# Hybrid image block: four-direction selective scan, convolution, spectral, attention and feed-forward layers

A Trainium2 kernel in Tile, and a series of changes to it. Each change is traced through the code, then its result is given.

The kernel runs four images of 96 channels through a four-direction selective scan, a convolution block, a spectral layer, an attention-like layer and FP8 feed-forward layers. The scan is the main loop: `scans` walks 12 units for each chunk, with GpSimd forming inputs, ScalarE decays, VectorE the recurrences and TensorE the sums. All other work is written as generators grouped in `Stage` objects, and `advance` steps them between scan units within the `room` of each engine and the three "mm" PSUM banks. Results pass between stages through DRAM images; stores are queued by `later` and traced by `flush`, and `fill` starts no new stream while a store is queued. `need` forces stages forward when the scan is about to load a chunk that is not yet traced.

## The inputs

The reference program's inputs, by name, type and shape:

~~~text
x: float32 [4, 96, 64, 64]
L0_conv_Win: float32 [192, 96]
L0_conv_conv_w: float32 [192, 1, 3, 3]
L0_conv_conv_b: float32 [192]
L0_conv_sel_w: float32 [4, 38, 192]
L0_conv_dt_w: float32 [4, 192, 6]
L0_conv_dt_b: float32 [4, 192]
L0_conv_A_logs: float32 [768, 16]
L0_conv_Ds: float32 [768]
L0_conv_ln_g: float32 [192]
L0_conv_ln_b: float32 [192]
L0_conv_Wout: float32 [96, 192]
L1_conv_w1: float32 [576, 96]
L1_conv_g1: float32 [576]
L1_conv_b1: float32 [576]
L1_conv_m1: float32 [576]
L1_conv_v1: float32 [576]
L1_conv_wd: float32 [576, 1, 3, 3]
L1_conv_gd: float32 [576]
L1_conv_bd: float32 [576]
L1_conv_md: float32 [576]
L1_conv_vd: float32 [576]
L1_conv_w2: float32 [96, 576]
L1_conv_g2: float32 [96]
L1_conv_b2: float32 [96]
L1_conv_m2: float32 [96]
L1_conv_v2: float32 [96]
L2_attn_w1: float32 [192, 96]
L2_attn_bn1_gamma: float32 [192]
L2_attn_bn1_beta: float32 [192]
L2_attn_bn1_mean: float32 [192]
L2_attn_bn1_var: float32 [192]
L2_attn_r: float32 [192, 192]
L2_attn_i: float32 [192, 192]
L2_attn_rb: float32 [192]
L2_attn_ib: float32 [192]
L2_attn_w2: float32 [96, 192]
L2_attn_bn2_gamma: float32 [96]
L2_attn_bn2_beta: float32 [96]
L2_attn_bn2_mean: float32 [96]
L2_attn_bn2_var: float32 [96]
L2_ffn_W1: float32 [384, 96]
L2_ffn_b1: float32 [384]
L2_ffn_W2: float32 [96, 384]
L2_ffn_b2: float32 [96]
L3_attn_Wqkv: float32 [96, 288]
L3_attn_bqkv: float32 [288]
L3_attn_Wff: float32 [96, 96]
L3_attn_bff: float32 [96]
L3_ffn_W1: float32 [384, 96]
L3_ffn_b1: float32 [384]
L3_ffn_W2: float32 [96, 384]
L3_ffn_b2: float32 [96]
~~~

## The kernel

This version passes the check below. Parts that the changes do not touch are left out, as marked.

~~~python
from contextlib import ExitStack, nullcontext
import numpy as np
import concourse.bass as bass
import concourse.tile as tile
from concourse import mybir
from concourse._compat import with_exitstack
F32 = mybir.dt.float32
F16 = mybir.dt.float16
F8 = mybir.dt.float8e5
AF = mybir.ActivationFunctionType
ALU = mybir.AluOpType
AX = mybir.AxisListType
PSUM = bass.MemoryType.PSUM
B, C, H, W = 4, 96, 64, 64
L = H * W
K, NS, R, DI = 4, 16, 6, 192
NE = R + 2 * NS
HID, NT1 = 576, 5
FF = 4 * C
CH = 512
NCH = L // CH
RPC = CH // W
NTOK = L // 128
NI, NJ = DI // 32, NS // 4
ROWB = 256
KORDER = (0, 1, 3, 2)
SCAN = {"rep_d": 3, "rep_g": 3, "rep_BC": 5, "db": 3, "hs": 2, "hc": 4}
POOL_C = (1, 3, 6, 8, 10)
TMP, IN = 9, 4
PC = NI * NJ // 2
PAIRS = K * NCH * PC
WORK = {"weights": 30.0, "turn": 40.0, "norm": 15.0, "none": 0.0, "front": 450.0, "conv": 100.0,
        "spectral": 110.0, "layer_2": 180.0, "product": 2.0, "layer_3": 130.0}
SHARE = {"pe": (2.2, 3.0), "act": (1.6, 1.9), "dve": (0.7, 1.6)}
NQ, NG, NPAIR = 4, HID // 32, H // 2
COLS = [
    ("convb_a", 1), ("convb_b", 1), ("ds_a", 4), ("ds_b", 4), ("one", 1),
    ("lng_a", 1), ("lng_b", 1), ("lnb_a", 1), ("lnb_b", 1),
    ("gd", 5), ("bd", 5), ("md", 5), ("vd", 5),
    ("g2", 1), ("b2", 1), ("m2", 1), ("v2", 1),
# ... lines 41 to 43 left out
PREP = [("alog", 96), ("wd", 6 * NG)]
ROWS = [
    ("convw", 9 * DI), ("g1", HID), ("b1", HID), ("m1", HID), ("v1", HID), ("g2", C), ("v2", C),
    ("bn1_g", DI), ("bn1_b", DI), ("bn1_m", DI), ("bn1_v", DI), ("bn2_g", C), ("bn2_v", C),
    ("rd", DI), ("id", DI),
]
CST = [
# ... lines 51 to 53 left out
def _offsets(fields):
    at, out = 0, {}
    for name, n in fields:
        out[name] = slice(at, at + n)
        at += n
    return out, at
COL, NCOL = _offsets(COLS)
PRE, NPRE = _offsets(PREP)
ROW, NROW = _offsets(ROWS)
CS, NCS = _offsets(CST)
@with_exitstack
def hybrid_kernel(ctx: ExitStack, tc: tile.TileContext, a: dict):
    pe, ac, dv = ((lambda us, banks=0, ind=False, e=e: (e, us, banks, ind)) for e in ("pe", "act", "dve"))
    wait = lambda n: ("wait", n, 0, False)
    nc = tc.nc
# ... lines 69 to 72 left out
    pool = lambda name, bufs=1, **kw: ctx.enter_context(tc.tile_pool(name=name, bufs=bufs, **kw))
# ... lines 74 to 77 left out
    BANKS = {"mm": 3, "y": 1}
    alone, halves = [], []
    def turns(of):
        of.append(of.pop(0))
        return of[-1]
    def bank(tag="mm", turn=True):
        if alone and tag == "mm" and turn:
            tag = turns(alone)
        if tag == "da":
            if not halves:
                t = bank_pair()
                halves.extend([t[:, 1], t[:, 0]])
            return halves.pop()
        if tag == "mm":
            held_banks[0] += 1
        return psum.tile([128, CH], F32, name=f"ps_{tag}", tag=tag, bufs=BANKS[tag])
    held_banks = [0]
    def free(n=1):
        held_banks[0] -= n
    def bank_pair():
        return psum.tile([128, 2, CH], F32, name="ps_da", tag="da", bufs=2)
    tc.keep_in_program_order(nc.scalar.preload_act_table_set("natural_log_exp_and_others"))
    eps = small.tile([128, 1], F32, name="eps")
    nc.gpsimd.memset(eps, 1e-5)
    cols = small.tile([128, NCOL], F32, name="cols")
    cst = small.tile([128, NCS], F32, name="cst")
    def const(name, rows=slice(0, 128)):
        return cst[rows, CS[name]]
    def col(name, i=0, rows=slice(0, 128)):
        at = COL[name].start + i
        return cols[rows, at : at + 1]
    def load_row(out, name):
        load(out, a["rows"][:, ROW[name]].partition_broadcast(out.shape[0]))
        return out
    def rsqrt(out, var):
        act(out, var, AF.Ln, bias=eps[: out.shape[0]])
        act(out, out, AF.Exp, scale=-0.5)
    def batch_norm(s, t, g, b, m, v):
        yield ac(0.4)
        rsqrt(s, v)
        yield dv(0.3)
        nc.vector.tensor_mul(s, s, g)
        nc.vector.tensor_mul(t, m, s)
        nc.vector.tensor_sub(t, b, t)
    sp = pool("scan", bufs=2)
    bp = pool("beside", bufs=2)
    xp = small.tile([128, H + 2, W + 2], F32, name="xp")
    nc.gpsimd.memset(xp, 0.0)
    nc.gpsimd.memset(xp[C : C + 1], 1.0)
    xn = xp[:, 1 : H + 1, 1 : W + 1]
    def xn_rows(c, rows=128):
        return xn[:rows, c * RPC : (c + 1) * RPC, :]
    def big(name):
        return bp.tile([128, 6144], F32, name=name, tag="big", bufs=2)
    def pair(tag):
        return sp.tile([128, 2, CH], F32, name=tag, tag=tag, bufs=SCAN[tag])
    spare = []
    def tmp(name, shape=(128, CH), dtype=F32):
        if alone and dtype == F32:
            tag = turns(spare)
            if tag in SCAN:
                return pair(tag)[:, 0, : shape[1]]
        return bp.tile(list(shape), dtype, name=name, tag="tmp", bufs=TMP)
    def arrival(name):
        return bp.tile([128, CH], F32, name=name, tag="in", bufs=IN)
    def images(name, shape, zero=None, sets=2):
        out = []
        for i in range(sets):
            t = dram1.tile(shape, F32, name=f"{name}{i}")
            if zero is not None:
                zero(t)
            out.append(t)
        return out
    d_delta = [images(f"delta{k}_", [NCH, DI, CH]) for k in range(K)]
    d_du = [images(f"du{k}_", [NCH, DI, CH]) for k in range(K)]
    d_bc = [images(f"bc{k}_", [NCH, 2 * NS, CH]) for k in range(K)]
    d_y = [images(f"y{k}_", [NCH, 256, CH]) for k in range(K)]
    d_yt = images("yt_", [NCH, DI, CH])
    d_skip = images("skip_", [NCH, DI, CH], sets=3)
    d_x1 = images("x1_", [128, H + 2, W + 2], lambda t: store(t, a["padded"]))
    d_x2, d_half, d_x4 = (images(n, [C, L]) for n in ("x2_", "half_", "x4_"))
    def chunk(c):
        return slice(c * CH, (c + 1) * CH)
    def split(t):
        return t.rearrange("p (a b) -> p a b", a=RPC)
    def view(t, o, c):
        if o == 0:
            return split(t[:, chunk(c)])
        return t.rearrange("p (h w) -> p w h", h=H)[:, c * RPC : (c + 1) * RPC, :]
    ident16 = small.tile([C, C], F16, name="ident16")
    sel = small.tile([128, 2, 2, 128], F32, name="sel")
    dtw = small.tile([128, K, DI], F32, name="dtw")
    taps = small.tile([128, 9, DI], F32, name="taps")
    aneg = small.tile([128, 96], F32, name="aneg")
    ds_a = small.tile([128, 1], F32, name="ds_a")
    ds_b = small.tile([64, 1], F32, name="ds_b")
    w1 = small.tile([128, HID], F32, name="w1")
    w2 = small.tile([128, NT1 + 1, C], F32, name="w2")
    wkv = small.tile([128, 2 * C], F32, name="wkv")
    wq = small.tile([C, C + 1], F32, name="wq")
    wff = small.tile([C, C], F32, name="wff")
    wa1 = small.tile([128, DI], F32, name="wa1")
    wa2 = small.tile([128, 2, C], F32, name="wa2")
    wout_bias = small.tile([C, 1], F32, name="wout_bias")
    wc_a = small.tile([128, C], F32, name="wc_a")
    wc_b = small.tile([128, C], F32, name="wc_b")
    rdid = small.tile([128, DI], F32, name="rdid")
    rib = small.tile([128, DI], F32, name="rib")
    m2 = small.tile([128, C], F32, name="m2")
    sd, td = (small.tile([128, NT1], F32, name=n) for n in ("sd", "td"))
    t2, ta2 = (small.tile([C, 1], F32, name=n) for n in ("t2", "ta2"))
    diags = dram1.tile([128, 6 * NG, 32], F32, name="diags")
    ffn = [(small.tile([128, FF], F8, name=f"w1q{n}"), small.tile([128, 3, C], F8, name=f"w2q{n}"),
            small.tile([128, 4], F32, name=f"bq{n}")) for n in range(2)]
    def scratch(t):
        at = 0
        def take(parts, *shape):
            nonlocal at
            n = int(np.prod(shape))
            at += n
            out = t[:parts, at - n : at]
            return out if len(shape) == 1 else out.rearrange("p (a b) -> p a b", b=shape[1])
        return take
# ... lines 201 to 217 left out
    def later_weights():
# ... lines 219 to 314 left out
        for n, (w1f, w2f), (wq1, wq2, bq) in zip(("f2", "f3"), floats, ffn):
            yield dv(1.5)
            b8 = bp.tile([128, 4], F8, name="b8", bufs=1)
# ... lines 318 to 323 left out
    to_store = []
    def later(out, t):
        to_store.append((out, t))
    def flush():
        while to_store:
            store(*to_store.pop(0))
    def ahead(n, first, items):
        items, got = list(items), []
        for i, item in enumerate(items):
            while len(got) < min(i + 1 + n, len(items)):
                got.append(first(items[len(got)]))
            yield item, got[i]
    def group_norm(b):
        def fetch(c):
            t = (tmp if b == 0 else arrival)("x")[:C]
            load(t, a["x"][b][:, chunk(c)])
            return t
        st = bp.tile([C, NCH, nc.vector.BN_STATS_DIM], F32, name="gn_st", bufs=1)
# ... lines 342 to 354 left out
        mv = bp.tile([C, 2], F32, name="gn_mv", bufs=1)
# ... lines 356 to 358 left out
        gm = bp.tile([C, 4], F32, name="gn_g", bufs=1)
# ... lines 360 to 381 left out
    def input_conv(u, c, done):
        ua, ub = u
        def window(t, c):
            dy, dx = divmod(t, 3)
            return xp[:, c * RPC + dy : c * RPC + dy + RPC, dx : dx + W]
        for e in (0, 1):
            for t in range(9):
                yield pe(0.9, int(t == 0), True)
                if t == 0:
                    p = bank()
                mm(p, lhsT=taps[:, t, 0:128], rhs=window(t, c + e), start=t == 0, stop=t == 8)
            yield ac(0.6)
            act(ua[:, chunk(c + e)], p, AF.Identity, bias=col("convb_a"))
            free()
        for t in range(9):
            yield pe(0.9, int(t == 0), True)
            if t == 0:
                p = bank()
            for e in (0, 1):
                mm(p[64 * e : 64 * e + 64], lhsT=taps[:, t, 128:DI], rhs=window(t, c + e), start=t == 0, stop=t == 8)
        for e in (0, 1):
            for dup in (0, 64):
                yield ac(0.6)
                act(ub[dup : dup + 64, chunk(c + e)], p[64 * e : 64 * e + 64], AF.Identity,
                    bias=col("convb_b", rows=slice(64 * e, 64 * e + 64)))
        free()
        yield ac(4.8)
        with tc.high_priority():
            cs = slice(c * CH, (c + 2) * CH)
            act(ua[:, cs], ua[:, cs], AF.Silu)
            last = act(ub[:, cs], ub[:, cs], AF.Silu)
            with tc.issue_after(last.ins) if clock[0] < 0 else nullcontext():
                nc.scalar.preload_act_table_set("natural_log_exp_and_others")
        done.update((c, c + 1))
    def scan_inputs(b, u, o, c, done):
        i = b % 2
        while not done.issuperset([c] if o == 0 else range(NCH)):
            yield wait(1)
        ua, ub = u
        yield pe(1.8, 1)
        p = bank()
        mm(p, lhsT=sel[:, o, 0, :], rhs=view(ua, o, c), start=True, stop=False)
        mm(p, lhsT=sel[:, o, 1, :], rhs=view(ub, o, c), start=False, stop=True)
        yield ac(0.7)
        xd = tmp("xd")
        act(xd, p, AF.Identity, bias=col("one"))
        free()
        for e in (0, 1):
            later(d_bc[o + 2 * e][i][c], xd[64 * e : 64 * e + 2 * NS])
        for part in range(3):
            yield pe(0.9, 1, part > 0)
            p = bank()
            if part < 2:
                mm(p, lhsT=dtw[:, o + 2 * part, 0:128], rhs=xd, start=True, stop=True)
                at = [(slice(0, 128), o + 2 * part, slice(0, 128))]
            else:
                for e in (0, 1):
                    mm(p[64 * e : 64 * e + 64], lhsT=dtw[:, o + 2 * e, 128:DI], rhs=xd, start=True, stop=True)
                at = [(slice(64 * e, 64 * e + 64), o + 2 * e, slice(128, DI)) for e in (0, 1)]
            yield ac(0.65)
            z = tmp("z")
            act(z, p, AF.Abs)
            yield ac(0.65)
            act(z, z, AF.Exp, scale=-1.0)
            yield ac(0.65)
            act(z, z, AF.Ln, bias=1.0)
            yield dv(0.7)
            nc.vector.scalar_tensor_tensor(p, p, 0.0, z, ALU.max, ALU.add)
            yield dv(0.85)
            g = tmp("g")
            nc.vector.tensor_mul(split(g), split(p), view(ub if part == 2 else ua, o, c))
            for rows, k, ch in at:
                later(d_du[k][i][c][ch], g[rows])
            yield ac(0.6, 0, True)
            nc.scalar.copy(z, p)
            free()
            for rows, k, ch in at:
                later(d_delta[k][i][c][ch], z[rows])
        traced[b].add((o, c))
    def skip_term(b, u, c, done):
        while c not in done:
            yield wait(1)
        for t, lo, d in ((u[0], 0, ds_a), (u[1], 128, ds_b)):
            m = d.shape[0]
            yield ac(0.7)
            s = tmp("skip")
            act(s[:m], t[:m, chunk(c)], AF.Copy, scale=d)
            later(d_skip[b % 3][c][lo : lo + m], s[:m])
    def turn(b):
        im = b % 2
        while scanned[b] < 3 * NCH:
            yield wait(1)
        parts = [big("ya"), big("yb")]
        for lo in (0, 128):
            for t, k in zip(parts, (1, 3)):
                load(t[:, :L].rearrange("p (c l) -> p c l", c=NCH),
                     d_y[k][im][:, lo : lo + 128, :].rearrange("c p l -> p c l"))
            yield wait(10)
            m, weights = (128, const("ident")) if lo == 0 else (64, const("two")[:, :64])
            for c in reversed(range(NCH)):
                yield pe(1.9, 1, True)
                p = bank()[:m]
                for n, t in enumerate(parts):
                    rhs = t[:, :L].rearrange("p (w h) -> p h w", h=H)[:, c * RPC : (c + 1) * RPC, :]
                    mm(split(p), lhsT=weights, rhs=rhs, start=n == 0, stop=n == 1)
                yield ac(0.6)
                s = tmp("yrow")[:m]
                nc.scalar.copy(s, p)
                free()
                later(d_yt[im][c][lo : lo + m], s)
            yield wait(2)
    def scan_output(b, c):
        im = b % 2
        while scanned[b] < 4 * NCH - c:
            yield wait(1)
        parts = [of[c] for of in (d_skip[b % 3], d_yt[im], d_y[0][im], d_y[2][im])]
        def fetch(*of):
            s = arrival("ypart")
            at = 0
            for x in of:
                load(s[at : at + x.shape[0]], x)
                at += x.shape[0]
            return s
        y = []
        whole = [fetch(of[:128]) for of in parts[:2]]
        yield wait(3)
        yield pe(1.8, 1)
        p = bank()
        for n in range(4):
            if n == 2:
                whole += [fetch(of[:128]) for of in parts[2:]]
                yield wait(3)
                yield pe(1.8)
            mm(p, lhsT=const("ident"), rhs=whole[n], start=n == 0, stop=n == 3)
        stacked = [fetch(parts[0][128:], parts[1][128:]), fetch(parts[2][128:]), fetch(parts[3][128:])]
        yield ac(0.6)
        s = tmp("yrow")
        nc.scalar.copy(s, p)
        free()
        y.append(s)
        yield wait(2)
        yield pe(2.7, 1)
        p = bank()
        for n, s in enumerate(stacked):
            mm(p, lhsT=const("two"), rhs=s, start=n == 0, stop=n == 2)
        yield ac(0.6)
        s = tmp("yrow")
        nc.scalar.copy(s, p)
        free()
# ... lines 531 to 561 left out
        later(d_x1[im][:C, 1 + c * RPC : 1 + (c + 1) * RPC, 1 : W + 1], split(x[:C]))
    def conv_block(b):
        im = b % 2
        held = {}
        quads = [list(range(q, min(q + 4, NG))) for q in range(0, NG, 4)]
        slot = 0
        def memory():
            held["w"], held["h"] = big("wd"), big("h1")
            load(held["w"][:, : 6 * NG * 32].rearrange("p (g m) -> p g m", m=32), diags)
            ring = held["h"][:, : 8 * 8 * (W + 2)].rearrange("p (s r w) -> p s r w", s=8, r=8)
            held["wd"] = held["w"][:, : 6 * NG * 32].rearrange("p (g o x m) -> p g o x m", g=NG, o=2, x=3)
            held["ring"] = ring
            at = [(held["h"], 8 * 8 * (W + 2) + n * CH) for n in range(3)]
            at += [(held["w"], 6 * NG * 32 + 18 * (W + 2) + n * CH) for n in range(2)]
            held["spare"] = [t[:, lo : lo + CH] for t, lo in at]
            yield dv(0.3)
            for edge in (0, W + 1):
                nc.vector.memset(ring[:, :, :, edge : edge + 1], 0.0)
# ... lines 580 to 592 left out
        def rows(c):
# ... lines 594 to 636 left out
            for half in (0, 1):
                later(d_x2[im][:C, chunk(2 * c + half)], o[half][:C])
                yield from layer_norm(o[half][:C], xn_rows(2 * c + half, C), C)
        def outputs(first, last):
            for c in range(first, last - 1, -1):
                yield from scan_output(b, c)
# ... lines 643 to 649 left out
    def layer_norm(x, out, rows=128):
        yield pe(0.9, 1)
        p = bank()
        mm(p, lhsT=const("cen", slice(0, x.shape[0])), rhs=x, start=True, stop=True)
        yield ac(0.7)
        r = tmp("r")
        act(r, p, AF.Square)
        yield pe(0.9, 1)
        v = bank()
        mm(v, lhsT=const("mean"), rhs=r, start=True, stop=True)
        yield ac(1.3)
        rsqrt(r, v)
        free()
        yield dv(0.85)
        if out.dtype == F8:
            nc.vector.tensor_tensor(out, r, p, ALU.mult, saturate=False)
        else:
            nc.vector.tensor_mul(out, split(r[:rows]), split(p[:rows]))
        free()
    def feed_forward(x, weights):
        wq1, wq2, bq = weights
        xq = tmp("xq", (128, CH), F8)
        yield from layer_norm(x[:C], xq)
        hq = tmp("hq", (128, 3, CH), F8)
        for m in range(3):
            yield pe(0.5, 1, m > 0)
            p = bank()
            mm(p, lhsT=wq1[:, m * 128 : (m + 1) * 128], rhs=xq, start=True, stop=True)
            yield ac(0.65)
            acc = tmp("acc16", (128, CH), F16)
            nc.scalar.copy(acc, p)
            free()
            yield ac(0.65)
            act(acc, acc, AF.Relu, bias=bq[:, m : m + 1])
            yield ac(0.65)
            nc.scalar.activation(hq[:, m, :], acc, AF.Copy, saturate=False)
        yield pe(1.4, 1)
        p = bank()
        for m in range(3):
            mm(p[:C], lhsT=wq2[:, m, :], rhs=hq[:, m, :], start=m == 0, stop=m == 2)
        yield ac(0.65)
        acc = tmp("acc16", (128, CH), F16)
        nc.scalar.copy(acc[:C], p[:C])
        free()
        yield ac(0.65)
        act(acc[:C], acc[:C], AF.Identity, bias=bq[:C, 3:4])
        yield pe(1.4, 1)
        p = bank()
        mm(p[:C], lhsT=ident16, rhs=acc[:C], start=True, stop=False)
        mm(p[:C], lhsT=const("ident", slice(0, C))[:, :C], rhs=x[:C], start=False, stop=True)
        yield ac(0.65)
        nc.scalar.copy(x[:C], p[:C])
        free()
    def load_x(src, c):
        x = arrival("xc")
        load(x[:C], src[:C, chunk(c)])
        return x
    def spectral(b, hh):
        im = b % 2
        tok = xn.rearrange("p a b -> p b a")
# ... lines 710 to 741 left out
        def table(name, g, n):
            t = arrival("tab").rearrange("p (a b) -> p a b", a=n)
            load(t, a[name][:, g * n : g * n + n, :])
            return t
# ... lines 746 to 772 left out
        for g, tab in ahead(2, lambda g: table("gtab", g, 8), range(8)):
# ... lines 774 to 779 left out
            yield ac(1.1)
            nc.scalar.copy(y[:C, :, g * 8 : g * 8 + 8].rearrange("p a b -> p b a"),
                           p[:C].rearrange("p (b a) -> p b a", b=8))
            free()
        halves_of[b] = yf
        if hh == 0:
            later(d_half[im], yf[:C])
    halves_of = {}
    def layers_2_and_3(b):
        im = b % 2
        small_sums = {}
        def layer_2(c):
            x, first = load_x(d_x2[im], c), load_x(d_half[im], c)
            yield wait(3)
            yield pe(2.7, 1)
# ... lines 795 to 798 left out
            yield ac(0.65)
            act(x[:C], p[:C], AF.Identity, bias=ta2)
            free()
            yield from feed_forward(x, ffn[0])
            later(d_x4[im][:C, chunk(c)], x[:C])
            yield from layer_norm(x[:C], xn_rows(c, C), C)
            last = CH // 128 - 1
            for t in range(last + 2):
                yield pe(0.6, 2 if t == 0 else int(t <= last))
                if t == 0:
                    pg = bank("mm", False)
                else:
                    mm(pg[:C, :C], lhsT=kv[:, C : 2 * C], rhs=kv[:, :C], start=t == 1, stop=t == last + 1)
                if t <= last:
                    at = c * RPC + t * 2
                    p = bank()
                    for e in (0, 1):
                        mm(p[64 * e : 64 * e + 64, : 2 * C], lhsT=xn[:, at + e, :], rhs=wkv, start=True, stop=True)
                    yield ac(0.4)
                    kv = tmp("kv", (128, 2 * C))
                    nc.scalar.copy(kv, p[:, : 2 * C])
                    free()
            yield dv(0.2)
            if "vk" not in small_sums:
                small_sums["vk"] = bp.tile([C, C], F32, name="vk", bufs=1)
                nc.vector.tensor_copy(small_sums["vk"], pg[:C, :C])
            else:
                nc.vector.tensor_add(small_sums["vk"], small_sums["vk"], pg[:C, :C])
            free()
        def product():
# ... lines 829 to 835 left out
            m1 = bp.tile([C, C], F32, name="m1", bufs=1)
# ... lines 837 to 843 left out
            free()
        def layer_3(c):
            x = load_x(d_x4[im], c)
            yield wait(3)
            yield pe(1.8, 1)
            p = bank()
            mm(p[:C], lhsT=m2, rhs=xn_rows(c), start=True, stop=False)
            mm(p[:C], lhsT=const("ident", slice(0, C))[:, :C], rhs=x[:C], start=False, stop=True)
            yield ac(0.65)
            act(x[:C], p[:C], AF.Identity, bias=col("bff", rows=slice(0, C)))
            free()
            yield from feed_forward(x, ffn[1])
            later(a["out"][b][:, chunk(c)], x[:C])
        return [
            Stage("spectral", 1, spectral(b, 0)),
            Stage("spectral", 1, spectral(b, 1)),
            Stage("layer_2", 2, *(layer_2(c) for c in range(NCH))),
            Stage("product", 1, product()),
            Stage("layer_3", 2, *(layer_3(c) for c in range(NCH))),
        ]
    def front(b):
        u, done = [], set()
        def memory():
            u.extend([big("ua")[:, :L], big("ub")[:, :L]])
            yield wait(0)
        streams = []
        for c in range(0, NCH, 2):
            streams.append(input_conv(u, c, done))
            for e in (c, c + 1):
                streams += [scan_inputs(b, u, 0, e, done), skip_term(b, u, e, done)]
        streams += [scan_inputs(b, u, 1, c, done) for c in range(NCH)]
        return [Stage("norm", 1, group_norm(b)), Stage("none", 1, memory()), Stage("front", 3, *streams)]
    PASSES = ((0, 1), (2,))
    scanned = [0] * B
    traced = [set() for _ in range(B)]
    def plan(b):
        out = [Stage("weights", 1, later_weights())] if b == 0 else [Stage("turn", 1, turn(b - 1))]
        if b + 1 < B:
            out += front(b + 1)
        if b > 0:
            out += conv_block(b - 1) + layers_2_and_3(b - 1)
        if b + 1 == B:
            out += [Stage("turn", 1, turn(b))] + conv_block(b)
        return out
    def scans(stages):
        steps = []
        for b in range(B):
            for k in KORDER:
                for n in range(NCH):
                    steps.append({"b": b, "k": k, "c": NCH - 1 - n if k >= 2 else n, "n": n, "BC": {}, "d": {}, "g": {}})
        units = []
        for number, step in enumerate(steps):
            step["at"] = number % (K * NCH)
            u = 0
            for which, chans in enumerate(PASSES):
                for j in range(NJ):
                    for i in chans:
                        units.append({"step": step, "number": number, "u": u, "j": j, "i": i, "pass": which,
                                      "pool": u in POOL_C})
                        u += 1
        def load_states(step, j):
            t = pair("rep_BC")
            of = d_bc[step["k"]][step["b"] % 2][step["c"], 8 * j : 8 * j + 8].rearrange("(s e) l -> s (e l)", e=2)
            load(t.rearrange("p e l -> p (e l)"), of.unsqueeze(0).to_broadcast([32, 4, 2 * CH]))
            step["BC"][j] = t
        def load_channels(step, i, name):
            t = pair(f"rep_{name}")
            of = (d_delta if name == "d" else d_du)[step["k"]][step["b"] % 2][step["c"], 64 * i : 64 * i + 64]
            load(t.rearrange("p e l -> p (e l)"),
                 of.rearrange("(p e) l -> p (e l)", e=2).unsqueeze(1).to_broadcast([32, 4, 2 * CH]))
            step[name][i] = t
        def need(step):
            while (step["k"] % 2, step["c"]) not in traced[step["b"]]:
                force(stages)
            flush()
        LOADS = {4: [("BC", 0)], 5: [("g", 0)], 6: [("g", 1), ("d", 0)], 7: [("d", 1)], 10: [("BC", 1), ("g", 2)],
                 11: [("BC", 2), ("d", 2)], PC: [("BC", 3)]}
        def fetch(step, what):
            for name, i in what:
                if name == "BC":
                    load_states(step, i)
                else:
                    load_channels(step, i, name)
        both = lambda t: t.unsqueeze(1).to_broadcast([128, 2, CH])
        def inputs(x):
            x["db"] = pair("db")
            nc.gpsimd.tensor_mul(x["db"], x["step"]["g"][x["i"]], both(x["step"]["BC"][x["j"]][:, 0]))
        def decays(x):
            x["da"] = bank_pair()
            for e in (0, 1):
                av = (x["step"]["k"] * NI + 2 * x["i"] + e) * NJ + x["j"]
                act(x["da"][:, e], x["step"]["d"][x["i"]][:, e], AF.Exp, scale=aneg[:, av : av + 1])
        def states(x):
            step, u = x["step"], x["u"]
            order = slice(None, None, -1) if step["k"] >= 2 else slice(None)
            x["h"] = pair("hs") if x["pool"] else x["da"]
            for e in (0, 1):
                start = 0.0 if step["n"] == 0 else steps[x["number"] - 1]["last"][:, 2 * u + e : 2 * u + e + 1]
                nc.vector.tensor_tensor_scan(
                    x["h"][:, e, order], x["da"][:, e, order], x["db"][:, e, order], start, ALU.mult, ALU.add
                )
        def keep(x):
            step, u = x["step"], x["u"]
            if step["n"] < NCH - 1:
                if "last" not in step:
                    step["last"] = sp.tile([128, NI * NJ], F32, name="state")
                end = 0 if step["k"] >= 2 else CH - 1
                nc.scalar.copy(step["last"][:, 2 * u : 2 * u + 2], x["h"][:, :, end])
        def product(x):
            x["hc"] = pair("hc")
            x["made"] = (nc.gpsimd if x["pool"] else nc.vector).tensor_mul(
                x["hc"], x["h"], both(x["step"]["BC"][x["j"]][:, 1]))
        due = {}
        for at in range(1, len(units), 2):
            group = units[at - 1 : at + 1]
            when = max(at - 1 + n + (3 if x["pool"] else 2) for n, x in enumerate(group))
            due.setdefault(when, []).append(group)
        def sums(group):
            step, first, last = group[0]["step"], group[0]["j"] == 0, group[1]["j"] == NJ - 1
            if first:
                step["y"] = bank("y")
            y = step["y"]
            made = None
            for m in (1, 0):
                x = group[m]
                for e in (1, 0):
                    q = 2 * m + e
                    done = mm(y[32 * q : 32 * q + 32], lhsT=const("stack"), rhs=x["hc"][:, e],
                              start=first or (x["pass"] == 0 and x["j"] == 0), stop=last or (x["pass"] == 0 and x["j"] == NJ - 1))
                    if made is None:
                        made = group[0]["made"]
                        tc.add_manual_dep(done.ins, made.ins.name, mybir.DependencyInfo(
                            mybir.DependencyClass.Sync, mybir.DependencyReason.DATA), reason="sums")
            if last:
                yt = sp.tile([128, CH], F32, name="yt")
                nc.scalar.copy(yt, y)
                to = d_y[step["k"]][step["b"] % 2][step["c"]]
                for m in (0, 1):
                    at = 128 * group[0]["pass"] + 64 * m
                    later(to[at : at + 64].rearrange("(p e) l -> e p l", e=2), yt[64 * m : 64 * m + 64])
                if group[0]["pass"] == 1:
                    scanned[step["b"]] += 1
        owed = 0.0
        need(steps[0])
        for what in LOADS.values():
            fetch(steps[0], what)
        inputs(units[0])
        inputs(units[1])
        decays(units[0])
        for slot in range(len(units) + 6):
            clock[0] = slot
            x = units[slot] if slot < len(units) else None
            flush()
            if x is not None:
                if x["u"] == 0:
                    b = x["step"]["b"]
                    if x["step"]["at"] == 0:
                        stages += plan(b)
                    left = PAIRS - x["step"]["at"] * PC
                    own = 0.0
                    if b + 1 == B and left > PAIRS // 4:
                        own = sum(s.work for s in stages[-6:])
                        left -= PAIRS // 4
                    rate = max(sum(s.work for s in stages) - own, 0.0) / left
                    if x["number"] > 0:
                        fetch(x["step"], LOADS[PC])
                if x["number"] + 1 < len(steps) and x["u"] in LOADS:
                    if x["u"] == 4:
                        need(steps[x["number"] + 1])
                    fetch(steps[x["number"] + 1], LOADS[x["u"]])
            if slot + 2 < len(units):
                inputs(units[slot + 2])
            if 0 < slot <= len(units):
                if units[slot - 1]["pool"]:
                    product(units[slot - 1])
                keep(units[slot - 1])
            if slot + 1 < len(units):
                decays(units[slot + 1])
            if x is not None:
                states(x)
                if not x["pool"]:
                    product(x)
            for group in due.get(slot, ()):
                sums(group)
            for e, (share, most) in SHARE.items():
                room[e] = min(room[e] + share, most)
            tensor[0] = 0.0
            owed = min(owed + rate, 8.0)
            while owed > 0.0:
                did = advance(stages)
                if did is None:
                    break
                owed -= did
        flush()
    clock, tensor = [-1], [0.0]
    room = {e: most for e, (_, most) in SHARE.items()}
    class Stage:
        def __init__(self, name, width, *streams):
            self.name, self.width, self.waiting = name, width, list(streams)
            self.work = WORK[name]
            self.active = []
        def fill(self):
            if to_store:
                return True
            while self.waiting and len(self.active) < self.width:
                stream = {"steps": self.waiting.pop(0), "was": "wait", "at": clock[0]}
                stream["next"] = next(stream["steps"], None)
                if stream["next"] is not None:
                    self.active.append(stream)
            return bool(self.active)
        def step(self, stream):
            engine, us, _, _ = stream["next"]
            stream["was"], stream["next"] = engine, next(stream["steps"], None)
            stream["at"] = clock[0]
            if stream["next"] is None:
                self.active.remove(stream)
            if engine == "wait":
                return 0.0
            self.work = max(self.work - us, 0.0)
            return us
    def fits(stream):
        engine, us, banks, ind = stream["next"]
        if engine == "wait":
            return clock[0] >= stream["at"] + us
        if not (ind or stream["was"] in ("wait", engine) or stream["at"] < clock[0]):
            if stream["was"] != "pe" or tensor[0] > 1.9:
                return False
        return room[engine] >= min(us, SHARE[engine][1])
    def advance(stages):
        while stages and not stages[0].fill():
            stages.pop(0)
        if stages:
            for stream in stages[0].active:
                engine, us, banks, _ = stream["next"]
                if banks and held_banks[0] + banks > BANKS["mm"]:
                    break
                if fits(stream):
                    if engine != "wait":
                        room[engine] -= us
                    if engine == "pe":
                        tensor[0] += us
                    return stages[0].step(stream)
        return None
    def force(stages):
        while not stages[0].fill():
            stages.pop(0)
        active = stages[0].active
        flush()
        for n, stream in enumerate(active):
            if not stream["next"][2] or clock[0] < 0 or alone or held_banks[0] + stream["next"][2] <= BANKS["mm"]:
                active.append(active.pop(n))
                stages[0].step(stream)
                break
        flush()
    stages = front(0)
    while not traced[0].issuperset([(0, 0), (0, 1)]):
        force(stages)
    with tc.manual_schedule(engines={nc.tensor.engine, nc.scalar.engine, nc.vector.engine, nc.gpsimd.engine, nc.sync.engine}):
        scans(stages)
    alone += ["mm", "da", "da", "mm", "mm", "da", "da", "y"]
    spare += ["tmp", "rep_d", "tmp", "rep_BC", "tmp", "hc"]
    stages += layers_2_and_3(B - 1)
    while stages:
        if stages[0].fill():
            force(stages)
        else:
            stages.pop(0)
def _constants():
    f = np.float32
    i64 = np.arange(64)
    def pack(fields, width, values):
        out = np.zeros((128, width), f)
        for name, v in values.items():
            s = fields[name]
            out[: v.shape[0], s] = v
        return out
    cen = np.eye(DI) - 1.0 / DI
    th = 2 * np.pi * np.outer(i64, i64) / 64
    c, s = np.cos(th), np.sin(th)
# ... lines 1123 to 1125 left out
    padded[C, 1:-1, 1:-1] = 1.0
    wide = np.pad(cen, ((0, 0), (0, ROWB - DI)))
    cst = pack(CS, NCS, {
        "ident": np.eye(128), "two": np.tile(np.eye(64, 128), (2, 1)), "cen_a": wide[:128], "cen_b": wide[128:],
        "stack": np.repeat(np.eye(32), 4, 0), "diag": np.tile(np.eye(32), (4, 1)),
# ... lines 1131 to 1140 left out
def _layout(v):
    def column(x):
        x = np.asarray(x)
        x = x.reshape(x.shape[0], -1)
        return np.pad(x, ((0, 128 - x.shape[0]), (0, 0)))
    def tiles(x, n):
        x = np.asarray(x)
        x = np.pad(x, [(0, n * 128 - x.shape[0])] + [(0, 0)] * (x.ndim - 1))
        return np.moveaxis(x.reshape(n, 128, *x.shape[1:]), 0, 1)
    def rows128(x, first=0):
        return np.pad(x, [(first, 128 - first - x.shape[0])] + [(0, 0)] * (x.ndim - 1))
# ... lines 1152 to 1164 left out
    cols = {
        "convb_a": l0["conv_b"][:128], "convb_b": np.tile(l0["conv_b"][128:], 2), "one": one,
# ... lines 1167 to 1174 left out
    for n in ("gd", "bd", "md", "vd"):
        cols[n] = np.concatenate([tiles(l1[n], NT1)[:, :NQ], np.tile(l1[n][128 * NQ :], 2)[:, None]], 1)
# ... lines 1177 to 1219 left out
def kernel(**inputs):
# ... lines 1221 to 1224 left out
    a = {
        n: nc.dram_tensor(f"in_{n}", x.shape, mybir.dt.from_np(x.dtype), kind="ExternalInput").ap()
        for n, x in arrays.items()
    }
    a["out"] = nc.dram_tensor("out", (B, C, L), F32, kind="ExternalOutput").ap()
# ... lines 1230 to 1234 left out
~~~

## The check

Each version is built for the chip and then run in the instruction-level simulator with its race detector on. The run must end, and the outputs must be finite and agree with the reference within bounds. A version can fail by a data race (a PSUM bank conflict among them), a semaphore race, a deadlock, NaN or inf, wrong values, a read of memory that it has not written, or a refusal by the build. The simulator fills memory that was never written with NaN and refuses most reads of bytes that still belong to an earlier tile. Tile gives a tile its slot at its first write; tiles of one tag take their slots in the order in which the code first writes them, while other ready work may be reordered; a deadlock over slots is found when the kernel is built.

## Change 1, to the kernel above

~~~diff
--- before.py
+++ after.py
@@ -802,22 +802,22 @@
             yield from feed_forward(x, ffn[0])
             later(d_x4[im][:C, chunk(c)], x[:C])
             yield from layer_norm(x[:C], xn_rows(c, C), C)
-            last = CH // 128 - 1
-            for t in range(last + 2):
-                yield pe(0.6, 2 if t == 0 else int(t <= last))
-                if t == 0:
-                    pg = bank("mm", False)
-                else:
-                    mm(pg[:C, :C], lhsT=kv[:, C : 2 * C], rhs=kv[:, :C], start=t == 1, stop=t == last + 1)
-                if t <= last:
-                    at = c * RPC + t * 2
-                    p = bank()
+            kv = [tmp("kv"), tmp("kv")]
+            for half, t in enumerate(kv):
+                yield pe(0.9, 1, half > 0)
+                p = bank()
+                for n in (0, 1):
                     for e in (0, 1):
-                        mm(p[64 * e : 64 * e + 64, : 2 * C], lhsT=xn[:, at + e, :], rhs=wkv, start=True, stop=True)
-                    yield ac(0.4)
-                    kv = tmp("kv", (128, 2 * C))
-                    nc.scalar.copy(kv, p[:, : 2 * C])
-                    free()
+                        mm(p[64 * e : 64 * e + 64, 2 * C * n : 2 * C * n + 2 * C],
+                           lhsT=xn[:, c * RPC + 4 * half + 2 * n + e, :], rhs=wkv, start=True, stop=True)
+                yield ac(0.6)
+                nc.scalar.copy(t[:, : 4 * C], p[:, : 4 * C])
+                free()
+            yield pe(0.9, 1)
+            pg = bank()
+            for n in range(4):
+                of = kv[n // 2][:, 2 * C * (n % 2) : 2 * C * (n % 2) + 2 * C]
+                mm(pg[:C, :C], lhsT=of[:, C:], rhs=of[:, :C], start=n == 0, stop=n == 3)
             yield dv(0.2)
             if "vk" not in small_sums:
                 small_sums["vk"] = bp.tile([C, C], F32, name="vk", bufs=1)
~~~

In `layer_2`, the change packs two token pairs into each bank `p`, keeps both `kv` tiles, and takes `pg` after them through the ordinary `bank()`, with its four products in a row. Two things are to be checked: whether each column range of `p` and `kv` holds the token rows that `pg` must sum, and whether tiles of tag "tmp" and "mm" always find a slot across both active streams.

`RPC` is 8, so a chunk is eight rows of 64 tokens. Over `half`, `n` and `e`, `4 * half + 2 * n + e` takes 0 to 7 once each. A product lands in partitions from `64 * e` and columns from `192 * n`, 384 of the bank's 512. Both column ranges use `start=True` in the same quadrants. The Trainium skill's "PSUM — Partial Sum Buffer" says such a matmul clears written-bits, not data; each product is one matmul, so the first range survives the second. The copy keeps the columns, and `of` cuts the same 192 for `n` 0 to 3. `pg` therefore sums all eight rows, with no yield between start and stop.

A tile takes its slot at its first write, so each `kv` counts from its copy. A stream holds at most three "tmp" tiles (`xq`, `hq`, `acc16`), or two `kv`; two streams need six of nine. Each of the three `pe` steps opens one bank, and three `free()` calls follow the last readers. Once `alone` is set, `bank()` rotates over eight banks while two streams hold at most four.

Verdict: it passes the check.

Result: the version passed the check.

## Change 2, to the kernel above

This one passes the check and is taken as given; a later change starts from it.

~~~diff
--- before.py
+++ after.py
@@ -29,9 +29,9 @@
 TMP, IN = 9, 4
 PC = NI * NJ // 2
 PAIRS = K * NCH * PC
-WORK = {"weights": 30.0, "turn": 40.0, "norm": 15.0, "none": 0.0, "front": 450.0, "conv": 100.0,
-        "spectral": 110.0, "layer_2": 180.0, "product": 2.0, "layer_3": 130.0}
-SHARE = {"pe": (2.2, 3.0), "act": (1.6, 1.9), "dve": (0.7, 1.6)}
+WORK = {"weights": 30.0, "turn": 40.0, "norm": 13.0, "none": 0.0, "front": 422.0, "conv": 93.6,
+        "spectral": 111.2, "layer_2": 231.0, "product": 1.2, "layer_3": 153.6}
+SHARE = {"pe": (2.4, 3.0), "act": (1.8, 2.0), "dve": (0.7, 1.6)}
 NQ, NG, NPAIR = 4, HID // 32, H // 2
 COLS = [
     ("convb_a", 1), ("convb_b", 1), ("ds_a", 4), ("ds_b", 4), ("one", 1),
@@ -148,12 +148,12 @@
                 zero(t)
             out.append(t)
         return out
-    d_delta = [images(f"delta{k}_", [NCH, DI, CH]) for k in range(K)]
-    d_du = [images(f"du{k}_", [NCH, DI, CH]) for k in range(K)]
-    d_bc = [images(f"bc{k}_", [NCH, 2 * NS, CH]) for k in range(K)]
+    d_delta = [images(f"delta{k}_", [NCH, DI, CH], sets=3) for k in range(K)]
+    d_du = [images(f"du{k}_", [NCH, DI, CH], sets=3) for k in range(K)]
+    d_bc = [images(f"bc{k}_", [NCH, 2 * NS, CH], sets=3) for k in range(K)]
     d_y = [images(f"y{k}_", [NCH, 256, CH]) for k in range(K)]
     d_yt = images("yt_", [NCH, DI, CH])
-    d_skip = images("skip_", [NCH, DI, CH], sets=3)
+    d_skip = images("skip_", [NCH, DI, CH], sets=B)
     d_x1 = images("x1_", [128, H + 2, W + 2], lambda t: store(t, a["padded"]))
     d_x2, d_half, d_x4 = (images(n, [C, L]) for n in ("x2_", "half_", "x4_"))
     def chunk(c):
@@ -414,7 +414,7 @@
                 nc.scalar.preload_act_table_set("natural_log_exp_and_others")
         done.update((c, c + 1))
     def scan_inputs(b, u, o, c, done):
-        i = b % 2
+        i = b % 3
         while not done.issuperset([c] if o == 0 else range(NCH)):
             yield wait(1)
         ua, ub = u
@@ -466,7 +466,7 @@
             yield ac(0.7)
             s = tmp("skip")
             act(s[:m], t[:m, chunk(c)], AF.Copy, scale=d)
-            later(d_skip[b % 3][c][lo : lo + m], s[:m])
+            later(d_skip[b][c][lo : lo + m], s[:m])
     def turn(b):
         im = b % 2
         while scanned[b] < 3 * NCH:
@@ -494,7 +494,7 @@
         im = b % 2
         while scanned[b] < 4 * NCH - c:
             yield wait(1)
-        parts = [of[c] for of in (d_skip[b % 3], d_yt[im], d_y[0][im], d_y[2][im])]
+        parts = [of[c] for of in (d_skip[b], d_yt[im], d_y[0][im], d_y[2][im])]
         def fetch(*of):
             s = arrival("ypart")
             at = 0
@@ -876,15 +876,14 @@
     PASSES = ((0, 1), (2,))
     scanned = [0] * B
     traced = [set() for _ in range(B)]
-    def plan(b):
-        out = [Stage("weights", 1, later_weights())] if b == 0 else [Stage("turn", 1, turn(b - 1))]
-        if b + 1 < B:
-            out += front(b + 1)
-        if b > 0:
-            out += conv_block(b - 1) + layers_2_and_3(b - 1)
-        if b + 1 == B:
-            out += [Stage("turn", 1, turn(b))] + conv_block(b)
-        return out
+    def middle(b):
+        return [Stage("turn", 1, turn(b))] + conv_block(b)
+    def plan():
+        out = [Stage("weights", 1, later_weights())] + front(1) + front(2)
+        out += middle(0) + layers_2_and_3(0) + front(3)
+        for b in (1, 2):
+            out += middle(b) + layers_2_and_3(b)
+        return out + middle(3)
     def scans(stages):
         steps = []
         for b in range(B):
@@ -903,12 +902,12 @@
                         u += 1
         def load_states(step, j):
             t = pair("rep_BC")
-            of = d_bc[step["k"]][step["b"] % 2][step["c"], 8 * j : 8 * j + 8].rearrange("(s e) l -> s (e l)", e=2)
+            of = d_bc[step["k"]][step["b"] % 3][step["c"], 8 * j : 8 * j + 8].rearrange("(s e) l -> s (e l)", e=2)
             load(t.rearrange("p e l -> p (e l)"), of.unsqueeze(0).to_broadcast([32, 4, 2 * CH]))
             step["BC"][j] = t
         def load_channels(step, i, name):
             t = pair(f"rep_{name}")
-            of = (d_delta if name == "d" else d_du)[step["k"]][step["b"] % 2][step["c"], 64 * i : 64 * i + 64]
+            of = (d_delta if name == "d" else d_du)[step["k"]][step["b"] % 3][step["c"], 64 * i : 64 * i + 64]
             load(t.rearrange("p e l -> p (e l)"),
                  of.rearrange("(p e) l -> p (e l)", e=2).unsqueeze(1).to_broadcast([32, 4, 2 * CH]))
             step[name][i] = t
@@ -984,6 +983,7 @@
                 if group[0]["pass"] == 1:
                     scanned[step["b"]] += 1
         owed = 0.0
+        stages += plan()
         need(steps[0])
         for what in LOADS.values():
             fetch(steps[0], what)
@@ -996,15 +996,7 @@
             flush()
             if x is not None:
                 if x["u"] == 0:
-                    b = x["step"]["b"]
-                    if x["step"]["at"] == 0:
-                        stages += plan(b)
-                    left = PAIRS - x["step"]["at"] * PC
-                    own = 0.0
-                    if b + 1 == B and left > PAIRS // 4:
-                        own = sum(s.work for s in stages[-6:])
-                        left -= PAIRS // 4
-                    rate = max(sum(s.work for s in stages) - own, 0.0) / left
+                    rate = sum(s.work for s in stages) / (len(units) - slot)
                     if x["number"] > 0:
                         fetch(x["step"], LOADS[PC])
                 if x["number"] + 1 < len(steps) and x["u"] in LOADS:
@@ -1066,7 +1058,7 @@
         if engine == "wait":
             return clock[0] >= stream["at"] + us
         if not (ind or stream["was"] in ("wait", engine) or stream["at"] < clock[0]):
-            if stream["was"] != "pe" or tensor[0] > 1.9:
+            if (stream["was"], engine) not in (("pe", "act"), ("pe", "dve"), ("act", "dve")) or tensor[0] > 2.2:
                 return False
         return room[engine] >= min(us, SHARE[engine][1])
     def advance(stages):
~~~

## Change 3, on top of change 2

~~~diff
--- before.py
+++ after.py
@@ -802,22 +802,22 @@
             yield from feed_forward(x, ffn[0])
             later(d_x4[im][:C, chunk(c)], x[:C])
             yield from layer_norm(x[:C], xn_rows(c, C), C)
-            last = CH // 128 - 1
-            for t in range(last + 2):
-                yield pe(0.6, 2 if t == 0 else int(t <= last))
-                if t == 0:
-                    pg = bank("mm", False)
-                else:
-                    mm(pg[:C, :C], lhsT=kv[:, C : 2 * C], rhs=kv[:, :C], start=t == 1, stop=t == last + 1)
-                if t <= last:
-                    at = c * RPC + t * 2
-                    p = bank()
+            kv = [tmp("kv"), tmp("kv")]
+            for half, t in enumerate(kv):
+                yield pe(0.9, 1, half > 0)
+                p = bank()
+                for n in (0, 1):
                     for e in (0, 1):
-                        mm(p[64 * e : 64 * e + 64, : 2 * C], lhsT=xn[:, at + e, :], rhs=wkv, start=True, stop=True)
-                    yield ac(0.4)
-                    kv = tmp("kv", (128, 2 * C))
-                    nc.scalar.copy(kv, p[:, : 2 * C])
-                    free()
+                        mm(p[64 * e : 64 * e + 64, 2 * C * n : 2 * C * n + 2 * C],
+                           lhsT=xn[:, c * RPC + 4 * half + 2 * n + e, :], rhs=wkv, start=True, stop=True)
+                yield ac(0.6)
+                nc.scalar.copy(t[:, : 4 * C], p[:, : 4 * C])
+                free()
+            yield pe(0.9, 1)
+            pg = bank()
+            for n in range(4):
+                of = kv[n // 2][:, 2 * C * (n % 2) : 2 * C * (n % 2) + 2 * C]
+                mm(pg[:C, :C], lhsT=of[:, C:], rhs=of[:, :C], start=n == 0, stop=n == 3)
             yield dv(0.2)
             if "vk" not in small_sums:
                 small_sums["vk"] = bp.tile([C, C], F32, name="vk", bufs=1)
@@ -1065,11 +1065,12 @@
         while stages and not stages[0].fill():
             stages.pop(0)
         if stages:
+            banks_left = BANKS["mm"] - held_banks[0]
             for stream in stages[0].active:
                 engine, us, banks, _ = stream["next"]
-                if banks and held_banks[0] + banks > BANKS["mm"]:
-                    break
-                if fits(stream):
+                if banks and banks > banks_left:
+                    banks_left = 0
+                elif fits(stream):
                     if engine != "wait":
                         room[engine] -= us
                     if engine == "pe":
~~~

The change packs `layer_2`'s token products two pairs to a bank with `pg` taken last, and lets `advance` step later streams past one short of banks. Two things are to be checked: whether `pg` still sums every token of the chunk exactly once, and whether streams that overtake leave each "tmp" and "mm" tile's last use traced before a later tile needs its slot.

The old loop gave rows `2 * t + e` to four tiles. The new index `4 * half + 2 * n + e` covers the same 0 to 7, two pairs to a bank at columns 0 and 192. `of` takes tile `n // 2` and columns from `192 * (n % 2)`, so four products read four distinct pairs, with `of[:, C:]` and `of[:, :C]` in the roles that they had. `start=n == 0` and `stop=n == 3` stand in one step, and `pg` is a fresh bank. Each of the 512 tokens is summed once.

`banks_left` is 3 minus `held_banks[0]`, and a step that opens a bank passes only if it fits. `free()` follows the traced reader of every bank, so `advance` never opens a fourth "mm" tile while three have uses to come. A stream short of a bank sets `banks_left = 0`: later ones may take only steps without banks, which is how `layer_norm` reaches its `free()`. In `layer_2` a stream holds at most `xq`, `hq` and one `acc16`, or two `kv`. Two streams hold at most six of nine "tmp" slots in whatever order they step, and in `front` three streams with at most one bank each are never short.

Verdict: it passes the check.

Result: the version passed the check.

## Change 4, to the kernel above

~~~diff
--- before.py
+++ after.py
@@ -1040,10 +1040,10 @@
     class Stage:
         def __init__(self, name, width, *streams):
             self.name, self.width, self.waiting = name, width, list(streams)
-            self.work = WORK[name]
+            self.work, self.ended = WORK[name], clock[0]
             self.active = []
         def fill(self):
-            if to_store:
+            if self.active and self.ended == clock[0]:
                 return True
             while self.waiting and len(self.active) < self.width:
                 stream = {"steps": self.waiting.pop(0), "was": "wait", "at": clock[0]}
@@ -1088,13 +1088,13 @@
         while not stages[0].fill():
             stages.pop(0)
         active = stages[0].active
-        flush()
         for n, stream in enumerate(active):
             if not stream["next"][2] or clock[0] < 0 or alone or held_banks[0] + stream["next"][2] <= BANKS["mm"]:
                 active.append(active.pop(n))
                 stages[0].step(stream)
                 break
-        flush()
+        if clock[0] < 0 or alone:
+            flush()
     stages = front(0)
     while not traced[0].issuperset([(0, 0), (0, 1)]):
         force(stages)
~~~

The change replaces `fill`'s test of `to_store` with one on a new `ended` field, and makes `force` flush only before the scans or once `alone` is set. Two things are to be checked: whether queued stores to DRAM images are traced before any newly started stream loads them, and whether "tmp" tiles waiting in `to_store` are stored before repeated `force` calls in `need` reuse their slots.

`ended` is set only in `__init__`, so `fill` now admits streams with stores queued. In the slots of `scans`, `alone` is empty and `clock[0]` is not negative, so `force` never flushes there; within `need` only the `flush()` after its loop does. In that loop `layer_3` can load `d_x4` ahead of its queued store, and the `yrow` tiles of `turn` can fill "tmp". Both come after the slot fault in `layer_2`, which stops the build.

In `stages`, `front(b + 1)` stands behind `layers_2_and_3(b - 2)` of the previous plan. A `layer_2` stream at its two-bank step, with the second holding `p` and `v` in `layer_norm`, meets 2 + 2 > 3, and `break` hides the second; `need` must push the stage.

Each stream loads `x` and `first` under tag "in", `IN` = 4. Three unstored `x` tiles and a new one fill it, and the new `first` waits. The stores that would free a slot stand behind that load in the manual order. VectorE waits on forced steps, so three units keep their "db" tiles and the next `inputs` waits too.

Verdict: it deadlocks.

Result: the version deadlocked.

~~~text
DeadlockException: Deadlock detected!
Tile db_25105 (needed by I-25106, InstTensorTensor from kernel.py::930) is waiting for a slot of tag 'db' (without tag= or offset=, a tile's tag is its name) of pool 'scan' (bufs=3); all of that tag's slots are held by db_23726, db_23737, db_25080.
Tile xc_23968 (needed by I-23969, InstDMACopy from kernel.py::705) is waiting for a slot of tag 'in' of pool 'beside' (bufs=4); all of that tag's slots are held by xc_20280, xc_23798, xc_23883, xc_23966.
If the tiles on a line above must be live at the same time, raise bufs= for their tag or give some of them another tag.
  line 1230, in kernel: with tile.TileContext(nc) as tc:
~~~
